# A change to a kernel

A Trainium2 kernel in Tile for eight cores. Each change is traced through the code before it is run; then its result is given, and at the end why.

## The inputs

From the reference program:

~~~python
kernel_name = 'mk_adaln_ffn_d2_seqx_r4_6b55d6'
~~~

The reference program's inputs, by name, type and shape, before any split over the cores:

~~~text
x: bfloat16 [16, 256, 512]
cond_2048: bfloat16 [16, 512]
L0_cond_rms_weight: bfloat16 [512]
L0_cond_Wk: bfloat16 [512, 512]
L0_cond_Wo: bfloat16 [512, 512]
L0_cond_ln_gamma: bfloat16 [512]
L0_cond_ln_beta: bfloat16 [512]
L0_ffn_w1: bfloat16 [2048, 512]
L0_ffn_w2: bfloat16 [2048, 512]
L0_ffn_w3: bfloat16 [512, 2048]
L1_ffn_Wr: bfloat16 [512, 8]
L1_ffn_We: bfloat16 [8, 512, 512]
L1_ffn_be: bfloat16 [8, 512]
~~~

## The kernel

This version passes the check below.

~~~python
from concourse import mybir
from concourse.masks import make_identity
F32 = mybir.dt.float32
BF16 = mybir.dt.bfloat16
F16 = mybir.dt.float16
U32 = mybir.dt.uint32
ALU = mybir.AluOpType
AF = mybir.ActivationFunctionType
AX = mybir.AxisListType
PE, DVE, ACT, POOL = mybir.EngineType.PE, mybir.EngineType.DVE, mybir.EngineType.Activation, mybir.EngineType.Pool
EIGHT = ("core_a", "core_b", "hbm")
GROUPS = [list(range(8))]
MAGIC = 1536.0
def input_shard_spec():
    return {
        "x": (EIGHT, None, None),
        "L0_ffn_w1": (EIGHT, None),
        "L0_ffn_w2": (EIGHT, None),
        "L0_ffn_w3": (None, EIGHT),
    }
def kernel(tc, ins, outs):
    nc = tc.nc
    x_d, cond_d = ins["x"], ins["cond_2048"]
    out_d = outs[0]
    V, S, G, T = nc.vector, nc.scalar, nc.gpsimd, nc.tensor
    with (
        tc.sbuf_pool(name="const", bufs=1) as cp,
        tc.sbuf_pool(name="work", bufs=2) as wp,
        tc.sbuf_pool(name="dual", bufs=2) as dp,
        tc.sbuf_pool(name="small", bufs=4) as sp,
        tc.psum_pool(name="pmm", bufs=4) as pmm,
        tc.psum_pool(name="ptr", bufs=2) as ptr,
        tc.psum_pool(name="pacc", bufs=2) as pacc,
    ):
        region = tc.manual_schedule(engines={PE, DVE, ACT, POOL})
        region.__enter__()
        st_cm = tc.sbuf_pool(name="start", bufs=1)
        stp = st_cm.__enter__()
        x_sb = cp.tile([128, 4, 512], BF16, name="x_sb")
        w12n = [stp.tile([128, 2, 512], BF16, name=f"w{k}n") for k in (1, 2)]
        w3n = stp.tile([128, 4, 256], BF16, name="w3n")
        wkn = stp.tile([128, 4, 512], BF16, name="wkn")
        won = stp.tile([128, 4, 512], BF16, name="won")
        condn = stp.tile([16, 512], BF16, name="condn")
        rmsn = stp.tile([4, 128], BF16, name="rmsn")
        gam = cp.tile([128, 512], BF16, name="gam")
        bet = cp.tile([128, 512], BF16, name="bet")
        wr = cp.tile([128, 4, 8], BF16, name="wr")
        be = cp.tile([8, 512], BF16, name="be")
        nc.sync.dma_start(out=x_sb[:], in_=x_d[:, :, :].rearrange("b (p t) c -> p b (t c)", t=2))
        nc.scalar.dma_start(out=condn[:], in_=cond_d[:, :])
        nc.scalar.dma_start(out=w12n[0][:], in_=ins["L0_ffn_w1"][:, :].rearrange("(j p) c -> p j c", p=128))
        nc.sync.dma_start(out=wkn[:], in_=ins["L0_cond_Wk"][:, :].rearrange("(a p) c -> p a c", p=128))
        nc.scalar.dma_start(out=w12n[1][:], in_=ins["L0_ffn_w2"][:, :].rearrange("(j p) c -> p j c", p=128))
        nc.sync.dma_start(out=rmsn[:], in_=ins["L0_cond_rms_weight"][:].rearrange("(a p) -> a p", p=128))
        nc.sync.dma_start(out=w3n[:], in_=ins["L0_ffn_w3"][:, :].rearrange("(a p) c -> p a c", p=128))
        nc.sync.dma_start(out=won[:], in_=ins["L0_cond_Wo"][:, :].rearrange("(a p) c -> p a c", p=128))
        nc.sync.dma_start(out=gam[:], in_=ins["L0_cond_ln_gamma"][:].partition_broadcast(128))
        nc.sync.dma_start(out=bet[:], in_=ins["L0_cond_ln_beta"][:].partition_broadcast(128))
        nc.sync.dma_start(out=wr[:], in_=ins["L1_ffn_Wr"][:, :].rearrange("(a p) e -> p a e", p=128))
        nc.sync.dma_start(out=be[:], in_=ins["L1_ffn_be"][:, :])
        sq = cp.tile([128, 512], BF16, name="sq")
        zb = stp.tile([128, 512], BF16, name="zb")
        V.memset(zb[:], 0.0)
        idb = cp.tile([128, 128], BF16, name="idb")
        make_identity(nc, idb[:])
        idh = cp.tile([128, 128], F16, name="idh")
        V.tensor_copy(idh[:], idb[:])
        id16 = cp.tile([16, 16], F32, name="id16")
        V.tensor_copy(id16[:], idb[0:16, 0:16])
        onesf = cp.tile([128, 128], F32, name="onesf")
        V.memset(onesf[:], 1.0)
        indf = cp.tile([128, 8], F32, name="indf")
        V.tensor_reduce(out=indf[:], in_=idb[:].rearrange("p (n k) -> p n k", k=16), axis=AX.X, op=ALU.add)
        ind = cp.tile([128, 8], BF16, name="ind")
        V.tensor_copy(ind[:], indf[:])
        mask2 = cp.tile([128, 64], BF16, name="mask2")
        V.tensor_tensor(out=mask2[:], in0=idb[:, 0:64], in1=idb[:, 64:128], op=ALU.add)
        iota8 = cp.tile([128, 8], F32, name="iota8")
        G.iota(iota8[:], pattern=[[1, 8]], base=0, channel_multiplier=0, allow_small_or_imprecise_dtypes=True)
        mhalf = cp.tile([128, 1], F32, name="mhalf")
        V.memset(mhalf[:], -0.5)
        coef = cp.tile([128, 8, 18], BF16, name="coef")
        V.memset(coef[:], 0.0)
        X = [cp.tile([128, 8, 136], BF16, name=f"X{b}") for b in range(2)]
        for b in range(2):
            V.memset(X[b][:, :, 0:8], 0.0)
        part = cp.tile([128, 3], F32, name="part")
        allpart = cp.tile([128, 8, 3], F32, name="allpart")
        w12 = [cp.tile([128, 8, 512], BF16, name=f"w12_{q}") for q in range(4)]
        w3 = [cp.tile([128, 8, 512], BF16, name=f"w3_{j}") for j in range(2)]
        sjs = [dp.tile([128, 2, 2, 4, 64], BF16, name="two") for j in range(2)]
        s12 = [sjs[q // 2][:, q % 2] for q in range(4)]
        s3 = [cp.tile([128, 512], BF16, name=f"s3_{j}") for j in range(2)]
        mw = cp.tile([128, 3], F32, name="mw")
        sw = cp.tile([128, 3], F32, name="sw")
        wq = [stp.tile([128, 2, 512], F16, name=f"wq{k}") for k in range(2)]
        w3q = stp.tile([128, 4, 256], F16, name="w3q")
        wkT = stp.tile([128, 4, 512], BF16, name="wkT")
        woT = stp.tile([128, 4, 512], BF16, name="woT")
        condT = cp.tile([128, 4, 16], F32, name="condT")
        qv = cp.tile([128, 4], F32, name="qv")
        W = cp.tile([128, 8, 18, 64], BF16, name="W")
        def bcast(cc, i, dst, src):
            cc.remote_dma_broadcast_einops(dst, src, remote_sem=cc.sems[i], repeat="R p c -> S p R c")
        def transpose_half(src, dst, hp, copy):
            pt = ptr.tile([128, 8, 128], BF16, name="tr")
            for h2 in range(2):
                for a in range(4):
                    T.transpose(pt[:, h2 * 4 + a], src[:, a, (2 * hp + h2) * 128:(2 * hp + h2 + 1) * 128], idb[:])
            copy(dst[:, 2 * hp:2 * hp + 2].rearrange("p a c -> p (a c)"), pt[:].rearrange("p a c -> p (a c)"))
        def rstd_pow(out, in_):
            G.tensor_tensor(out=out, in0=in_, in1=mhalf[0:out.shape[0], :], op=ALU.pow)
        def conv_weights(g, eng=G):
            eng.tensor_tensor(out=W[:, g], in0=mask2[:].unsqueeze(1).to_broadcast([128, 18, 64]),
                            in1=coef[:, g].unsqueeze(2).to_broadcast([128, 18, 64]), op=ALU.mult)
        cc_cm = tc.collective(replica_groups=GROUPS, shared_outs=[allpart[:], *[w[:] for w in w12], *[w[:] for w in w3]], sems=7)
        cc = cc_cm.__enter__()
        warm = pmm.tile([128, 512], F32, name="mm")
        def keep_warm(n):
            for _ in range(n):
                T.matmul(warm[:], lhsT=zb[:, 0:128], rhs=zb[:], start=True, stop=True)
        keep_warm(8)
        pbr = pacc.tile([128, 4, 16], F32, name="acc")
        for a in range(4):
            for b in range(2):
                for tt in range(2):
                    T.matmul(pbr[:, a, 8 * b:8 * b + 8], lhsT=x_sb[:, 2 * b + tt, a * 128:(a + 1) * 128], rhs=ind[:], start=(tt == 0), stop=(tt == 1))
        brf = stp.tile([128, 4, 16], F32, name="brf")
        V.tensor_copy(brf[:], pbr[:])
        br = stp.tile([128, 2, 4, 16], BF16, name="br")
        V.tensor_copy(br[:, 0], brf[:])
        V.tensor_tensor(out=br[:, 1], in0=brf[:], in1=br[:, 0], op=ALU.subtract)
        keep_warm(1)
        pcs = pacc.tile([128, 1024], BF16, name="acc")
        for a in range(4):
            T.transpose(pcs[:, a * 16:(a + 1) * 16], condn[:, a * 128:(a + 1) * 128], idb[0:16, 0:16])
        condn2 = woT[0:16, 2:4].rearrange("p a c -> p (a c)").rearrange("p (g s c) -> p g s c", g=8, s=2)
        for s in range(2):
            V.tensor_copy(condn2[:, :, s], condn[:].rearrange("p (g c) -> p g c", c=64))
        for g in range(8):
            T.transpose(pcs[:, 128 + 16 * g:144 + 16 * g], condn2[:, g].rearrange("p s c -> p (s c)"), idb[0:16, 0:16])
        V.tensor_copy(condT[:].rearrange("p a k -> p (a k)"), pcs[:, 0:64])
        taps = pcs[:, 128:256].rearrange("p (g k) -> p g k", k=16)
        V.tensor_copy(coef[0:64, :, 2:18], taps[0:64])
        V.tensor_copy(coef[64:128, :, 1:17], taps[64:128])
        conv_weights(0)
        conv_weights(1)
        S.activation(woT[:, 2 * 0:2 * 0 + 2], w12n[0][:], AF.Abs, accum_out=part[:, 0:1])
        transpose_half(wkn, wkT, 0, V.tensor_copy)
        transpose_half(wkn, wkT, 1, V.tensor_copy)
        S.activation(woT[:, 0:2], w12n[1][:], AF.Abs, accum_out=part[:, 1:2])
        V.tensor_reduce(out=part[:, 2:3], in_=w3n[:], axis=AX.XY, op=ALU.add, apply_absolute_value=True)
        bcast(cc, 0, allpart[:], part[:])
        pr = pacc.tile([128, 4], BF16, name="acc")
        T.transpose(pr[:], rmsn[:], idb[0:4, 0:4])
        keep_warm(3)
        V.tensor_tensor(out=qv[:], in0=pr[:], in1=condT[:, :, 1], op=ALU.mult)
        def project(wT):
            pk = pacc.tile([128, 4, 16], F32, name="acc")
            for kt in range(4):
                for i in range(2):
                    for a in range(4):
                        T.matmul(pk[:, kt], lhsT=wT[:, a, kt * 128:(kt + 1) * 128], rhs=br[:, i, a], start=(a + i == 0), stop=(a == 3 and i == 1))
            return pk
        pk = project(wkT)
        kqs = stp.tile([128, 2, 4, 16], F32, name="kqs")
        S.activation(kqs[:, 1], pk[:], AF.Square)
        V.tensor_tensor(out=kqs[:, 0], in0=pk[:], in1=qv[:].unsqueeze(2).to_broadcast([128, 4, 16]), op=ALU.mult)
        keep_warm(2)
        psc = pacc.tile([16, 2], F32, name="acc")
        for i in (1, 0):
            for kt in range(4):
                T.matmul(psc[:, i:i + 1], lhsT=kqs[:, i, kt], rhs=onesf[:, 0:1], start=(kt == 0), stop=(kt == 3))
        v16 = stp.tile([16, 3], F32, name="v16")
        V.tensor_scalar(out=v16[:, 0:1], in0=psc[:, 1:2], scalar1=1.0 / 512, scalar2=1e-6, op0=ALU.mult, op1=ALU.add)
        rstd_pow(v16[:, 1:2], v16[:, 0:1])
        V.tensor_tensor(out=v16[:, 2:3], in0=psc[:, 0:1], in1=v16[:, 1:2], op=ALU.mult)
        transpose_half(won, woT, 0, S.copy)
        transpose_half(won, woT, 1, V.tensor_copy)
        psb = pacc.tile([128, 16], F32, name="acc")
        T.matmul(psb[:], lhsT=v16[:, 2:3].to_broadcast([16, 128]), rhs=id16[:], start=True, stop=True)
        mx = stp.tile([128, 2], F32, name="mx")
        pb2 = psb[:].rearrange("p (b n) -> p b n", b=2)
        V.tensor_reduce(out=mx[:], in_=pb2, axis=AX.X, op=ALU.max)
        sc = stp.tile([128, 2, 8], F32, name="sc")
        V.tensor_tensor(out=sc[:], in0=pb2, in1=mx[:].unsqueeze(2).to_broadcast([128, 2, 8]), op=ALU.subtract)
        S.activation(sc[:], sc[:], AF.Exp)
        cc.wait_inc(cc.sems[0], 16, acquire=[allpart[:]])
        pm = pacc.tile([128, 24], F32, name="acc")
        T.matmul(pm[:], lhsT=onesf[:], rhs=allpart[:].rearrange("p r c -> p (r c)"), start=True, stop=True)
        V.tensor_reduce(out=mw[:], in_=pm[:].rearrange("p (r c) -> p c r", c=3), axis=AX.X, op=ALU.add)
        V.tensor_scalar(out=mw[:], in0=mw[:], scalar1=1.0 / (2048 * 512), scalar2=1e-5, op0=ALU.mult, op1=ALU.max)
        V.reciprocal(out=sw[:], in_=mw[:])
        def quant_w(dst, src, m):
            S.activation(dst, src, AF.Copy, scale=m, bias=MAGIC)
        def clip_w(dst):
            V.tensor_scalar(out=dst, in0=dst, scalar1=MAGIC - 1, scalar2=MAGIC + 1, op0=ALU.max, op1=ALU.min)
        for k in range(2):
            quant_w(wq[k][:, 0], w12n[k][:, 0], sw[:, k:k + 1])
        conv_weights(2)
        pP = project(woT)
        ssum = stp.tile([128, 2], F32, name="ssum")
        V.tensor_reduce(out=ssum[:], in_=sc[:], axis=AX.X, op=ALU.add)
        V.reciprocal(out=ssum[:], in_=ssum[:])
        at4 = stp.tile([128, 4, 16], F32, name="at4")
        V.tensor_tensor(out=at4[:], in0=pP[:], in1=sc[:].rearrange("p b n -> p (b n)").unsqueeze(1).to_broadcast([128, 4, 16]), op=ALU.mult)
        prf = stp.tile([128, 4, 2], F32, name="prf")
        V.tensor_reduce(out=prf[:], in_=at4[:].rearrange("p a (b n) -> p a b n", b=2), axis=AX.X, op=ALU.add)
        V.tensor_tensor(out=prf[:], in0=prf[:], in1=ssum[:].unsqueeze(1).to_broadcast([128, 4, 2]), op=ALU.mult)
        prh = stp.tile([128, 2, 4, 2], BF16, name="prh")
        V.tensor_copy(prh[:, 0], prf[:])
        V.tensor_tensor(out=prh[:, 1], in0=prf[:], in1=prh[:, 0], op=ALU.subtract)
        pproj = []
        def proj(b):
            pp = pacc.tile([128, 512], F32, name="acc")
            for a in range(4):
                for i in range(2):
                    T.matmul(pp[:, a * 128:(a + 1) * 128], lhsT=prh[:, i, a, b:b + 1].to_broadcast([128, 128]), rhs=idb[:], start=(i == 0), stop=(i == 1))
            pproj.append(pp)
        def trans12(j):
            for k in range(2):
                pt = ptr.tile([128, 8, 128], F16, name="tr")
                for it in range(4):
                    T.transpose(pt[:, it], wq[k][:, j, it * 128:(it + 1) * 128], idh[:])
                for u in range(2):
                    S.activation(s12[2 * j + u][:, k], pt[:, 0:4, u * 64:(u + 1) * 64], AF.Copy, bias=-MAGIC)
        def bcast12(j):
            for u in range(2):
                q = 2 * j + u
                bcast(cc, 1 + q, w12[q][:], s12[q].rearrange("p a b c -> p (a b c)"))
        def send3(j):
            pt = ptr.tile([128, 8, 128], F16, name="tr")
            for a in range(4):
                T.transpose(pt[:, a], w3q[:, a, j * 128:(j + 1) * 128], idh[:])
            S.activation(s3[j][:], pt[:, 0:4].rearrange("p a b -> p (a b)"), AF.Copy, bias=-MAGIC)
            bcast(cc, 5 + j, w3[j][:], s3[j][:])
        def quant_v(ss, d, name):
            v = sp.tile([128, 1], F32, name=f"{name}_v")
            V.tensor_scalar(out=v[:], in0=ss, scalar1=1.0 / d, scalar2=1e-6, op0=ALU.mult, op1=ALU.add)
            r = sp.tile([128, 1], F32, name=f"{name}_r")
            rstd_pow(r[:], v[:])
            return r
        def quant_m(r, mxv, name):
            dq = sp.tile([128, 1], F32, name=f"{name}_dq")
            V.tensor_scalar(out=dq[:], in0=mxv, scalar1=r[:], scalar2=1e-5, op0=ALU.mult, op1=ALU.max)
            V.tensor_scalar(out=dq[:], in0=dq[:], scalar1=1.0 / 127, scalar2=None, op0=ALU.mult)
            qm = sp.tile([128, 1], F32, name=f"{name}_qm")
            V.reciprocal(out=qm[:], in_=dq[:])
            V.tensor_tensor(out=qm[:], in0=qm[:], in1=r[:], op=ALU.mult)
            return qm, dq
        xqT, dq_x, qxs = {}, {}, {}
        def norm(t, late):
            z = wp.tile([128, 512], F32, name="z", bufs=4)
            (G if late else V).tensor_tensor(out=z[:], in0=x_sb[:, t], in1=pproj[t // 2][:], op=ALU.add)
            yield
            st = sp.tile([128, 6], F32, name="st")
            V.bn_stats(out=st[:], in_=z[:])
            mv = sp.tile([128, 2], F32, name="mv")
            V.bn_aggr(out=mv[:], in_=st[:])
            ve = sp.tile([128, 1], F32, name="ve")
            V.tensor_scalar(out=ve[:], in0=mv[:, 1:2], scalar1=1e-6, scalar2=None, op0=ALU.add)
            rs = sp.tile([128, 1], F32, name="rs")
            rstd_pow(rs[:], ve[:])
            yield
            if late:
                nb = sp.tile([128, 1], F32, name="nb")
                V.tensor_scalar(out=nb[:], in0=mv[:, 0:1], scalar1=rs[:], scalar2=-1.0, op0=ALU.mult, op1=ALU.mult)
                S.activation(z[:], z[:], AF.Identity, scale=rs[:], bias=nb[:])
                G.tensor_tensor(out=z[:], in0=z[:], in1=gam[:], op=ALU.mult)
                G.tensor_tensor(out=z[:], in0=z[:], in1=bet[:], op=ALU.add)
            else:
                V.scalar_tensor_tensor(out=z[:], in0=z[:], scalar=mv[:, 0:1], in1=gam[:], op0=ALU.subtract, op1=ALU.mult)
                yield
                V.scalar_tensor_tensor(out=z[:], in0=z[:], scalar=rs[:], in1=bet[:], op0=ALU.mult, op1=ALU.add)
            mz = sp.tile([128, 1], F32, name="mz")
            V.tensor_reduce(out=mz[:], in_=z[:], axis=AX.X, op=ALU.max, apply_absolute_value=True)
            ss = sp.tile([128, 1], F32, name="ssx")
            S.activation(sq[:], z[:], AF.Square, accum_out=ss[:])
            r = quant_v(ss[:], 512, "qx")
            yield
            qm, dq = quant_m(r, mz[:], "qx")
            qx = wp.tile([128, 512], F16, name="qx")
            if late:
                S.activation(qx[:], z[:], AF.Copy, scale=qm[:], bias=MAGIC)
            else:
                V.tensor_scalar(out=qx[:], in0=z[:], scalar1=qm[:], scalar2=MAGIC, op0=ALU.mult, op1=ALU.add)
            qxs[t] = qx
            dd = cp.tile([128, 2], F32, name=f"dd{t}")
            V.tensor_tensor(out=dd[:], in0=dq[:].to_broadcast([128, 2]), in1=mw[:, 0:2], op=ALU.mult)
            dq_x[t] = dd
            yield
        npt = {}
        def norm_t(t, part=None):
            if part in (None, 0):
                npt[t] = ptr.tile([128, 8, 128], F16, name="tr")
                for a in range(4):
                    T.transpose(npt[t][:, a], qxs[t][:, a * 128:(a + 1) * 128], idh[:])
            if part in (None, 1):
                xqT[t] = cp.tile([128, 4, 128], BF16, name=f"xqT{t}")
                V.tensor_scalar(out=xqT[t][:], in0=npt[t][:, 0:4], scalar1=MAGIC + 127, scalar2=-MAGIC, op0=ALU.min, op1=ALU.add)
        n0, n1, n2, n3 = (norm(t, t > 1) for t in range(4))
        clip_w(wq[0][:, 0])
        clip_w(wq[1][:, 0])
        proj(0)
        trans12(0)
        proj(1)
        bcast12(0)
        next(n0)
        pjs = cp.tile([128, 512], F32, name="pjs")
        S.copy(pjs[:], pproj[1][:])
        for k in range(2):
            quant_w(wq[k][:, 1], w12n[k][:, 1], sw[:, k:k + 1])
        next(n0)
        next(n0)
        next(n0)
        pp1, pproj[1] = pproj[1], pjs
        next(n2)
        next(n1)
        clip_w(wq[0][:, 1])
        clip_w(wq[1][:, 1])
        next(n0)
        norm_t(0, 0)
        trans12(1)
        bcast12(1)
        quant_w(w3q[:, 0:2], w3n[:, 0:2], sw[:, 2:3])
        quant_w(w3q[:, 2:4], w3n[:, 2:4], sw[:, 2:3])
        next(n3)
        next(n1)
        norm_t(0, 1)
        next(n1)
        clip_w(w3q[:])
        send3(0)
        send3(1)
        next(n1)
        next(n2)
        next(n1)
        next(n3)
        region.__exit__(None, None, None)
        region = tc.manual_schedule(engines={PE, POOL})
        region.__enter__()
        for q in range(4):
            cc.wait_inc(cc.sems[1 + q], 16, acquire=[w12[q][:]])
        for j in range(2):
            cc.wait_inc(cc.sems[5 + j], 16, acquire=[w3[j][:]])
        cc_cm.__exit__(None, None, None)
        st_cm.__exit__(None, None, None)
        we_cm = tc.sbuf_pool(name="experts", bufs=1)
        wep = we_cm.__enter__()
        we = [wep.tile([128, 4, 512], BF16, name=f"we{e}") for e in range(8)]
        for e in range(8):
            nc.sync.dma_start(out=we[e][:], in_=ins["L1_ffn_We"][e].rearrange("(a p) f -> p a f", p=128))
        x1 = cp.tile([128, 4, 512], BF16, name="x1")
        og = [cp.tile([128, 8, 512], BF16, name=f"og{t}") for t in range(4)]
        hs, mxs, sss, hT = {}, {}, {}, {}
        def up_init(t):
            hs[t] = wp.tile([128, 2, 2, 512], BF16, name="h")
            mxs[t] = sp.tile([128, 4], F32, name="mxc")
            sss[t] = sp.tile([128, 4], F32, name="ssc")
        def up(t, q):
            j, u = q // 2, q % 2
            h = hs[t]
            wv = w12[q][:].rearrange("p r (w i v) -> p r w i v", w=2, i=4)
            pa = pmm.tile([128, 512], F32, name="mm")
            for a in range(4):
                T.matmul(pa[:], lhsT=xqT[t][:, a], rhs=wv[:, :, 0, a], start=(a == 0), stop=(a == 3))
            pb = pmm.tile([128, 512], F32, name="mm")
            for a in range(4):
                T.matmul(pb[:], lhsT=xqT[t][:, a], rhs=wv[:, :, 1, a], start=(a == 0), stop=(a == 3))
            sl = wp.tile([128, 512], F32, name="z", bufs=4)
            S.activation(sl[:], pa[:], AF.Silu, scale=dq_x[t][:, 0:1])
            V.scalar_tensor_tensor(out=h[:, j, u], in0=pb[:], scalar=dq_x[t][:, 1:2], in1=sl[:], op0=ALU.mult, op1=ALU.mult)
            V.tensor_reduce(out=mxs[t][:, q:q + 1], in_=h[:, j, u], axis=AX.X, op=ALU.max, apply_absolute_value=True)
            S.activation(sq[:, 0:512], h[:, j, u], AF.Square, accum_out=sss[t][:, q:q + 1])
        dys = {}
        def quant_h(t):
            ss = sp.tile([128, 1], F32, name="ssh")
            V.tensor_reduce(out=ss[:], in_=sss[t][:], axis=AX.X, op=ALU.add)
            mh = sp.tile([128, 1], F32, name="mh")
            V.tensor_reduce(out=mh[:], in_=mxs[t][:], axis=AX.X, op=ALU.max)
            qm, dq = quant_m(quant_v(ss[:], 2048, "qh"), mh[:], "qh")
            dys[t] = sp.tile([128, 1], F32, name="dy")
            V.tensor_tensor(out=dys[t][:], in0=dq[:], in1=mw[:, 2:3], op=ALU.mult)
            qh = wp.tile([128, 2, 8, 2, 64], F16, name="qh")
            for j in range(2):
                V.tensor_scalar(out=qh[:, j].rearrange("p r u v -> p u r v"), in0=hs[t][:, j].rearrange("p u (r v) -> p u r v", r=8),
                                scalar1=qm[:], scalar2=MAGIC, op0=ALU.mult, op1=ALU.add)
            return qh
        hTs = {}
        def down_t(t, qh):
            hT = hTs[t] = wp.tile([128, 2, 8, 128], BF16, name="hT")
            for j in range(2):
                pt = ptr.tile([128, 8, 128], F16, name="tr")
                for r in range(8):
                    T.transpose(pt[:, r], qh[:, j, r].rearrange("p u v -> p (u v)"), idh[:])
                V.tensor_scalar(out=hT[:, j], in0=pt[:], scalar1=MAGIC + 127, scalar2=-MAGIC, op0=ALU.min, op1=ALU.add)
        def down_m(t):
            hT = hTs[t]
            py = pacc.tile([128, 512], F32, name="acc")
            for j in range(2):
                for r in range(8):
                    T.matmul(py[:], lhsT=hT[:, j, r], rhs=w3[j][:, r], start=(j + r == 0), stop=(j == 1 and r == 7))
            V.scalar_tensor_tensor(out=x1[:, t], in0=py[:], scalar=dys[t][:], in1=x_sb[:, t], op0=ALU.mult, op1=ALU.add)
        pX = {}
        def to_phase(t):
            b, tt = t // 2, t % 2
            if tt == 0:
                pX[b] = ptr.tile([128, 8, 128], BF16, name="tr")
            for g in range(8):
                T.transpose(pX[b][64 * tt:64 * tt + 64, g], x1[:, t, g * 64:(g + 1) * 64], idb[:])
            S.copy(X[b][64 * tt:64 * tt + 64, :, 8:136], pX[b][64 * tt:64 * tt + 64])
        def conv(b):
            xc = dp.tile([128, 4, 2, 128], BF16, name="two")
            for half in range(2):
                pc = pmm.tile([128, 4, 128], F32, name="mm")
                for gg in range(4):
                    g = 4 * half + gg
                    for d in range(9):
                        T.matmul(pc[:, gg], lhsT=W[:, g, 16 - 2 * d:18 - 2 * d].rearrange("p s c -> p (s c)"),
                                 rhs=X[b][:, g, 8 - d:136 - d], start=(d == 0), stop=(d == 8))
                pv = pc[:].rearrange("p (a g) c -> p a g c", g=2)
                for s in range(2):
                    for g2 in range(2):
                        o = xc[64 * g2:64 * g2 + 64, 2 * half:2 * half + 2, s]
                        i = pv[64 * (1 - s):64 * (1 - s) + 64, :, g2]
                        if (g2 + s) % 2 == 0:
                            S.copy(o, i)
                        else:
                            V.tensor_copy(o, i)
            return xc
        def router(t, xc):
            pl = pacc.tile([128, 8], F32, name="acc")
            for a in range(4):
                T.matmul(pl[:], lhsT=xc[:, a, t % 2], rhs=wr[:, a], start=(a == 0), stop=(a == 3))
            lg = sp.tile([128, 8], F32, name="lg")
            V.tensor_copy(lg[:], pl[:])
            v8 = sp.tile([128, 8], F32, name="v8")
            V.max(out=v8[:], in_=lg[:])
            i8 = sp.tile([128, 8], U32, name="i8")
            V.max_index(out=i8[:], in_max=v8[:], in_values=lg[:])
            gi = sp.tile([128, 4], F32, name="gi")
            V.tensor_copy(gi[:, 0:2], i8[:, 0:2])
            dl = sp.tile([128, 1], F32, name="dl")
            V.tensor_tensor(out=dl[:], in0=v8[:, 0:1], in1=v8[:, 1:2], op=ALU.subtract)
            th = sp.tile([128, 1], F32, name="th")
            S.activation(th[:], dl[:], AF.Tanh, scale=0.5)
            V.tensor_scalar(out=gi[:, 2:3], in0=th[:], scalar1=0.5, scalar2=0.5, op0=ALU.mult, op1=ALU.add)
            V.tensor_scalar(out=gi[:, 3:4], in0=th[:], scalar1=-0.5, scalar2=0.5, op0=ALU.mult, op1=ALU.add)
            g1 = sp.tile([128, 8], F32, name="g1")
            V.tensor_scalar(out=g1[:], in0=iota8[:], scalar1=gi[:, 0:1], scalar2=gi[:, 2:3], op0=ALU.is_equal, op1=ALU.mult)
            gt = cp.tile([128, 8], F32, name=f"gt{t}")
            V.tensor_scalar(out=gt[:], in0=iota8[:], scalar1=gi[:, 1:2], scalar2=gi[:, 3:4], op0=ALU.is_equal, op1=ALU.mult)
            V.tensor_tensor(out=gt[:], in0=gt[:], in1=g1[:], op=ALU.add)
            gb = sp.tile([128, 8], BF16, name="gb")
            V.tensor_copy(gb[:], gt[:])
            return gt, gb
        def gate_t(t, gb):
            pg = ptr.tile([8, 128], BF16, name="tr")
            T.transpose(pg[:], gb[:], idb[:])
            gT = cp.tile([8, 128], BF16, name=f"gT{t}")
            V.tensor_copy(gT[:], pg[:])
            return gT
        accs, outs_t = {}, {}
        def moe(t, xc, gt, experts, gb=None, c=slice(0, 512)):
            n = c.stop - c.start
            if t not in accs:
                accs[t] = wp.tile([128, 512], F32, name="macc")
                outs_t[t] = wp.tile([128, 512], BF16, name="o")
            acc, o = accs[t], outs_t[t]
            for e in experts:
                pe = pmm.tile([128, n], F32, name="mm")
                for a in range(4):
                    T.matmul(pe[:], lhsT=xc[:, a, t % 2], rhs=we[e][:, a, c], start=(a == 0), stop=(a == 3))
                V.scalar_tensor_tensor(out=(o[:, c] if e == 7 else acc[:, c]), in0=pe[:], scalar=gt[:, e:e + 1],
                                       in1=(x1[:, t, c] if e == 0 else acc[:, c]), op0=ALU.mult, op1=ALU.add)
                if e == 3:
                    if gb is not None:
                        gTs[t] = gate_t(t, gb)
                    pbe = pacc.tile([128, n], F32, name="acc")
                    T.matmul(pbe[:], lhsT=gTs[t][:], rhs=be[:, c], start=True, stop=True)
                    V.tensor_tensor(out=acc[:, c], in0=pbe[:], in1=acc[:, c], op=ALU.add)
        gTs = {}
        def store(co, i, t, c=slice(0, 512)):
            b, tt = t // 2, t % 2
            co.wait_inc(co.sems[i], 16, acquire=[og[t][:, :, c]])
            nc.sync.dma_start(out=out_d[:, :, c].rearrange("(r b) (p q) c -> b q p r c", b=2, q=2)[b, tt], in_=og[t][:, :, c])
        with tc.collective(replica_groups=GROUPS, shared_outs=[g[:] for g in og], sems=5, stream="out") as co:
            up_init(0)
            up_init(1)
            up(0, 0)
            next(n2)
            next(n3)
            up(0, 1)
            norm_t(1)
            up(1, 0)
            next(n2)
            next(n3)
            up(1, 1)
            up(0, 2)
            up(1, 2)
            norm_t(2)
            up(0, 3)
            q0 = quant_h(0)
            up(1, 3)
            q1 = quant_h(1)
            for g in range(3, 8):
                conv_weights(g)
            up_init(2)
            up(2, 0)
            norm_t(3)
            up(2, 1)
            down_t(0, q0)
            up(2, 2)
            down_m(0)
            down_t(1, q1)
            up(2, 3)
            q2 = quant_h(2)
            down_m(1)
            up_init(3)
            up(3, 0)
            to_phase(0)
            to_phase(1)
            up(3, 1)
            down_t(2, q2)
            xc0 = conv(0)
            down_m(2)
            gt0, gb0 = router(0, xc0)
            gt1, gb1 = router(1, xc0)
            up(3, 2)
            to_phase(2)
            up(3, 3)
            q3 = quant_h(3)
            moe(0, xc0, gt0, range(0, 5), gb0)
            down_t(3, q3)
            moe(0, xc0, gt0, range(5, 7))
            down_m(3)
            moe(0, xc0, gt0, range(7, 8))
            bcast(co, 0, og[0][:], outs_t[0][:])
            to_phase(3)
            moe(1, xc0, gt1, range(0, 2))
            xc1 = conv(1)
            moe(1, xc0, gt1, range(2, 4), gb1)
            gt2, gb2 = router(2, xc1)
            gt3, gb3 = router(3, xc1)
            moe(1, xc0, gt1, range(4, 8))
            bcast(co, 1, og[1][:], outs_t[1][:])
            moe(2, xc1, gt2, range(8), gb2)
            bcast(co, 2, og[2][:], outs_t[2][:])
            lo, hi = slice(0, 256), slice(256, 512)
            moe(3, xc1, gt3, range(8), gb3, lo)
            bcast(co, 3, og[3][:, :, lo], outs_t[3][:, lo])
            moe(3, xc1, gt3, range(8), None, hi)
            bcast(co, 4, og[3][:, :, hi], outs_t[3][:, hi])
            for t in range(3):
                store(co, t, t)
            store(co, 3, 3, lo)
            store(co, 4, 3, hi)
        we_cm.__exit__(None, None, None)
        region.__exit__(None, None, None)
~~~

## The check

Each version is built for the chip and then run in the instruction-level simulator with its race detector on. The run must end, and the outputs must be finite and agree with the reference within bounds. A version can fail by a data race, a semaphore race, a deadlock, NaN or inf, wrong values, a read of memory that it has not written, or a refusal by the build. The simulator fills memory that was never written with NaN and refuses most reads of bytes that still belong to an earlier tile. Tile gives a tile its slot at its first write; tiles of one tag take their slots in the order in which the code first writes them, while other ready work may be reordered; a deadlock over slots is found when the kernel is built. The race detector takes semaphore waits and drains, with what follows from them, as order. Queue order serves between TensorE's matmuls and transposes, except in the row-tile case below; on another engine it does not order a compute instruction's write after an earlier compute instruction's read, whatever the distance. It also counts as data races, when nothing orders them, two engines on one PSUM bank and 32-partition quadrant, reads included; two matmuls from different row tiles of one tiling mode into one bank and quadrant; and two Pool instructions in which different Q7 cores both read or both write the same 16 partitions, the cores being counted from each operand's start partition. A wait on an engine's compute instruction covers its earlier compute instructions. Most reads of SBUF or PSUM bytes last written under another tensor's name are refused, padding included.

## Change 1, to the kernel above

~~~diff
--- before.py
+++ after.py
@@ -229,11 +229,12 @@
             for u in range(2):
                 q = 2 * j + u
                 bcast(cc, 1 + q, w12[q][:], s12[q].rearrange("p a b c -> p (a b c)"))
+        w3_ready = {}
         def send3(j):
             pt = ptr.tile([128, 8, 128], F16, name="tr")
             for a in range(4):
                 T.transpose(pt[:, a], w3q[:, a, j * 128:(j + 1) * 128], idh[:])
-            S.activation(s3[j][:], pt[:, 0:4].rearrange("p a b -> p (a b)"), AF.Copy, bias=-MAGIC)
+            w3_ready[j] = S.activation(s3[j][:], pt[:, 0:4].rearrange("p a b -> p (a b)"), AF.Copy, bias=-MAGIC)
             bcast(cc, 5 + j, w3[j][:], s3[j][:])
         def quant_v(ss, d, name):
             v = sp.tile([128, 1], F32, name=f"{name}_v")
@@ -299,12 +300,41 @@
             if part in (None, 1):
                 xqT[t] = cp.tile([128, 4, 128], BF16, name=f"xqT{t}")
                 V.tensor_scalar(out=xqT[t][:], in0=npt[t][:, 0:4], scalar1=MAGIC + 127, scalar2=-MAGIC, op0=ALU.min, op1=ALU.add)
+        hs, mxs, sss, hT = {}, {}, {}, {}
+        def up_init(t):
+            hs[t] = wp.tile([128, 2, 2, 512], BF16, name="h")
+            mxs[t] = sp.tile([128, 4], F32, name="mxc")
+            sss[t] = sp.tile([128, 4], F32, name="ssc")
+        ups = {}
+        def up(t, q, post=True):
+            j, u = q // 2, q % 2
+            h = hs[t]
+            wv = w12[q][:].rearrange("p r (w i v) -> p r w i v", w=2, i=4)
+            pa = pmm.tile([128, 512], F32, name="mm")
+            for a in range(4):
+                T.matmul(pa[:], lhsT=xqT[t][:, a], rhs=wv[:, :, 0, a], start=(a == 0), stop=(a == 3))
+            pb = pmm.tile([128, 512], F32, name="mm")
+            for a in range(4):
+                T.matmul(pb[:], lhsT=xqT[t][:, a], rhs=wv[:, :, 1, a], start=(a == 0), stop=(a == 3))
+            ups[t, q] = pa, pb
+            if post:
+                up_post(t, q)
+        def up_post(t, q):
+            j, u = q // 2, q % 2
+            h = hs[t]
+            pa, pb = ups.pop((t, q))
+            sl = wp.tile([128, 512], F32, name="z", bufs=4)
+            S.activation(sl[:], pa[:], AF.Silu, scale=dq_x[t][:, 0:1])
+            V.scalar_tensor_tensor(out=h[:, j, u], in0=pb[:], scalar=dq_x[t][:, 1:2], in1=sl[:], op0=ALU.mult, op1=ALU.mult)
+            V.tensor_reduce(out=mxs[t][:, q:q + 1], in_=h[:, j, u], axis=AX.X, op=ALU.max, apply_absolute_value=True)
+            S.activation(sq[:, 0:512], h[:, j, u], AF.Square, accum_out=sss[t][:, q:q + 1])
         n0, n1, n2, n3 = (norm(t, t > 1) for t in range(4))
         clip_w(wq[0][:, 0])
         clip_w(wq[1][:, 0])
         proj(0)
         trans12(0)
         proj(1)
+        keep_warm(6)
         bcast12(0)
         next(n0)
         pjs = cp.tile([128, 512], F32, name="pjs")
@@ -314,31 +344,35 @@
         next(n0)
         next(n0)
         next(n0)
+        clip_w(wq[0][:, 1])
+        clip_w(wq[1][:, 1])
+        trans12(1)
+        keep_warm(3)
         pp1, pproj[1] = pproj[1], pjs
         next(n2)
-        next(n1)
-        clip_w(wq[0][:, 1])
-        clip_w(wq[1][:, 1])
         next(n0)
         norm_t(0, 0)
-        trans12(1)
+        keep_warm(2)
+        next(n1)
+        norm_t(0, 1)
         bcast12(1)
         quant_w(w3q[:, 0:2], w3n[:, 0:2], sw[:, 2:3])
         quant_w(w3q[:, 2:4], w3n[:, 2:4], sw[:, 2:3])
+        next(n1)
         next(n3)
         next(n1)
-        norm_t(0, 1)
+        clip_w(w3q[:])
         next(n1)
-        clip_w(w3q[:])
+        up_init(0)
+        up(0, 0, False)
         send3(0)
         send3(1)
-        next(n1)
         next(n2)
         next(n1)
-        next(n3)
         region.__exit__(None, None, None)
         region = tc.manual_schedule(engines={PE, POOL})
         region.__enter__()
+        up_post(0, 0)
         for q in range(4):
             cc.wait_inc(cc.sems[1 + q], 16, acquire=[w12[q][:]])
         for j in range(2):
@@ -349,29 +383,10 @@
         wep = we_cm.__enter__()
         we = [wep.tile([128, 4, 512], BF16, name=f"we{e}") for e in range(8)]
         for e in range(8):
-            nc.sync.dma_start(out=we[e][:], in_=ins["L1_ffn_We"][e].rearrange("(a p) f -> p a f", p=128))
+            ld = nc.sync.dma_start(out=we[e][:], in_=ins["L1_ffn_We"][e].rearrange("(a p) f -> p a f", p=128))
+            tc.add_manual_dep(ld.ins, w3_ready[1].ins.name, mybir.DependencyInfo(mybir.DependencyClass.Sync, mybir.DependencyReason.DATA), reason="expert loads follow the weight exchange")
         x1 = cp.tile([128, 4, 512], BF16, name="x1")
         og = [cp.tile([128, 8, 512], BF16, name=f"og{t}") for t in range(4)]
-        hs, mxs, sss, hT = {}, {}, {}, {}
-        def up_init(t):
-            hs[t] = wp.tile([128, 2, 2, 512], BF16, name="h")
-            mxs[t] = sp.tile([128, 4], F32, name="mxc")
-            sss[t] = sp.tile([128, 4], F32, name="ssc")
-        def up(t, q):
-            j, u = q // 2, q % 2
-            h = hs[t]
-            wv = w12[q][:].rearrange("p r (w i v) -> p r w i v", w=2, i=4)
-            pa = pmm.tile([128, 512], F32, name="mm")
-            for a in range(4):
-                T.matmul(pa[:], lhsT=xqT[t][:, a], rhs=wv[:, :, 0, a], start=(a == 0), stop=(a == 3))
-            pb = pmm.tile([128, 512], F32, name="mm")
-            for a in range(4):
-                T.matmul(pb[:], lhsT=xqT[t][:, a], rhs=wv[:, :, 1, a], start=(a == 0), stop=(a == 3))
-            sl = wp.tile([128, 512], F32, name="z", bufs=4)
-            S.activation(sl[:], pa[:], AF.Silu, scale=dq_x[t][:, 0:1])
-            V.scalar_tensor_tensor(out=h[:, j, u], in0=pb[:], scalar=dq_x[t][:, 1:2], in1=sl[:], op0=ALU.mult, op1=ALU.mult)
-            V.tensor_reduce(out=mxs[t][:, q:q + 1], in_=h[:, j, u], axis=AX.X, op=ALU.max, apply_absolute_value=True)
-            S.activation(sq[:, 0:512], h[:, j, u], AF.Square, accum_out=sss[t][:, q:q + 1])
         dys = {}
         def quant_h(t):
             ss = sp.tile([128, 1], F32, name="ssh")
@@ -428,12 +443,16 @@
                         else:
                             V.tensor_copy(o, i)
             return xc
+        pls = {}
         def router(t, xc):
-            pl = pacc.tile([128, 8], F32, name="acc")
+            b = t // 2
+            if t % 2 == 0:
+                pls[b] = pacc.tile([128, 2, 8], F32, name="acc")
+            pl = pls[b][:, t % 2]
             for a in range(4):
-                T.matmul(pl[:], lhsT=xc[:, a, t % 2], rhs=wr[:, a], start=(a == 0), stop=(a == 3))
+                T.matmul(pl, lhsT=xc[:, a, t % 2], rhs=wr[:, a], start=(a == 0), stop=(a == 3))
             lg = sp.tile([128, 8], F32, name="lg")
-            V.tensor_copy(lg[:], pl[:])
+            V.tensor_copy(lg[:], pl)
             v8 = sp.tile([128, 8], F32, name="v8")
             V.max(out=v8[:], in_=lg[:])
             i8 = sp.tile([128, 8], U32, name="i8")
@@ -473,9 +492,9 @@
                     T.matmul(pe[:], lhsT=xc[:, a, t % 2], rhs=we[e][:, a, c], start=(a == 0), stop=(a == 3))
                 V.scalar_tensor_tensor(out=(o[:, c] if e == 7 else acc[:, c]), in0=pe[:], scalar=gt[:, e:e + 1],
                                        in1=(x1[:, t, c] if e == 0 else acc[:, c]), op0=ALU.mult, op1=ALU.add)
-                if e == 3:
-                    if gb is not None:
-                        gTs[t] = gate_t(t, gb)
+                if e == 2 and gb is not None:
+                    gTs[t] = gate_t(t, gb)
+                if e == 6:
                     pbe = pacc.tile([128, n], F32, name="acc")
                     T.matmul(pbe[:], lhsT=gTs[t][:], rhs=be[:, c], start=True, stop=True)
                     V.tensor_tensor(out=acc[:, c], in0=pbe[:], in1=acc[:, c], op=ALU.add)
@@ -485,15 +504,14 @@
             co.wait_inc(co.sems[i], 16, acquire=[og[t][:, :, c]])
             nc.sync.dma_start(out=out_d[:, :, c].rearrange("(r b) (p q) c -> b q p r c", b=2, q=2)[b, tt], in_=og[t][:, :, c])
         with tc.collective(replica_groups=GROUPS, shared_outs=[g[:] for g in og], sems=5, stream="out") as co:
-            up_init(0)
             up_init(1)
-            up(0, 0)
+            up(0, 1)
+            norm_t(1)
+            next(n2)
+            up(1, 0)
+            next(n3)
             next(n2)
             next(n3)
-            up(0, 1)
-            norm_t(1)
-            up(1, 0)
-            next(n2)
             next(n3)
             up(1, 1)
             up(0, 2)
~~~

### Trace

1. Hunks in order.
 - `send3` keeps the ACT instruction in `w3_ready[j]`.
 - `up_init` and `up` move into the first region; `up` is split into matmuls (tag "mm") and `up_post` (tag "z", `hs`, `mxs`, `sss`).
 - `keep_warm(6)`, `(3)` and `(2)` are added, writing `warm`.
 - `clip_w(wq[k][:, 1])` and `trans12(1)` move earlier; the `next(n..)` calls and `norm_t(0, 1)` are reordered.
 - `up_init(0)` and `up(0, 0, False)` are placed before `send3(0)`; `up_post(0, 0)` follows the start of the second region.
 - The expert loads get a manual dependency on `w3_ready[1]`.
 - `router` puts two logits tiles into one PSUM tile `pls[b]`.
 - `moe` moves the gate transpose to e == 2 and the bias matmul to e == 6.
 - In the "out" collective, `up(0, 0)` goes away and the first `next` calls are reordered.

2. Generator counts. `n0` has five yields: calls are 1, then 3, then 1, so `qxs[0]` exists before `norm_t(0, 0)`. `n1` has five: after `keep_warm(2)`, after `quant_w`, after `next(n3)`, after `clip_w(w3q[:])`, and after the last region `next(n2)`; `norm_t(1)` comes later. `n2` (late) has four: two in the region, two in the collective before `norm_t(2)`. `n3` has four: one in the region, three in the collective. No StopIteration, and every `qxs[t]` exists before its transpose.

3. Tag "tr", two slots. The order is `trans12(0)` twice, `trans12(1)` twice, `npt[0]`, then `send3` twice. `trans12` reads its own tiles with ACT. `npt[0]` is read by `norm_t(0, 1)`, which stands before `send3(0)`. No tile is left open behind a later first write, so no cycle arises.

4. Is `wq[k][:, 1]` complete before `trans12(1)`? `quant_w(wq[k][:, 1], ...)` stands after `pjs`, before the three `next(n0)` calls; `clip_w` follows them and then `trans12(1)`. The order of write, clip, read is kept. `s12[2]` and `s12[3]` are written by it and sent later by `bcast12(1)`.

5. `keep_warm` writes `warm` from `zb`, in pool "start". `st_cm.__exit__` comes after every such call, and `warm` is held as the first "mm" slot. `pa` and `pb` of `up(0, 0)` take two further slots, so at most three of four are in use. `warm` is not touched afterwards. This closes.

6. Tag "z", four slots: `z` for n0, n2, n1, n3 fill them. `sl` of `up_post(0, 0)` is first written after `n0` is through, and `n1` is through as well at that point, so two slots are free while n2 and n3 are still open. `up(0, 1)` and `up(1, 0)` can use these two. Tag "qx", two slots: `qx2` and `qx3` follow `norm_t(0, 0)` and `norm_t(1)`, which release the earlier two.

7. What does `up(0, 0, False)` read? Its matmuls use `lhsT=xqT[t][:, a]` and `rhs=wv[:, :, 0, a]`, where `wv = w12[q][:].rearrange(...)`. `xqT[0]` is written by `norm_t(0, 1)` above. `w12[0]` is a shared output of the collective: `bcast(cc, 1 + q, w12[q][:], s12[q]...)` has each of the eight cores write its slice r into every core's `w12[0]`, with `remote_sem=cc.sems[1]`.

8. Where does this core learn that all eight slices have landed? The only lines are `cc.wait_inc(cc.sems[1 + q], 16, acquire=[w12[q][:]])` for q in 0..3. They stand after `region.__exit__`, after the new `region.__enter__` and after `up_post(0, 0)`. In the code before, `up(0, 0)` stood in the "out" collective, behind all those waits. Now its eight matmuls (a = 0..3 for `pa`, a = 0..3 for `pb`) stand before them in program order.

9. Could another wait order it? The only wait on `cc` above is `cc.wait_inc(cc.sems[0], 16, acquire=[allpart[:]])`, which covers `allpart` only, and each core's `part` is sent before its `w12` slices. A peer's `bcast12(0)` comes after that peer's `trans12(0)`, later than `sems[0]`, so that wait says nothing of `w12[0]`.

10. Could the local `bcast` supply the order? Even if the local send is tracked as a write to `w12[0]`, it stands for this core's own transfer. The other seven slices (512 columns each, `wv` spanning all eight r) are written by DMAs that other cores issue. No dependency among this core's instructions covers them. The Trainium skill's DMA page states that the full completion increment on the semaphore is what shows the data has landed; here nothing waits for `sems[1]` before the read.

11. Does PE program order help afterwards? `wait_inc` follows the matmuls in code order. An acquire that comes later can only place later reads behind the landing; it cannot bring earlier reads behind it. The remote writes and the PE reads of `w12[0]` are thus unordered on every schedule, whether or not the bytes happen to arrive in time. If a slice arrives later than the matmul, the read meets bytes that were never written; from bcast12(0) to the matmul lie all of n0, `trans12(1)` and `norm_t(0, 0)`, so the data may well have landed.

12. Manual dependency: `ld` comes after `w3_ready[1]`, an ACT instruction of the earlier region. It depends on `w3q` and PE transposes, none of which needs `we`. With the expert load as the waiting side, no cycle appears.

13. `router`: `pls[b]` is a [128, 2, 8] F32 tile, 64 bytes, in one bank. The four matmuls of t = 0 are finished before t = 1 starts; the Trainium skill's PSUM page says the first matmul's flag clears bits and not data, so the columns of t = 0 stay readable. The DVE copy of `pl` and the PE writes are on one tile, and Tile serializes two engines on one bank. This closes.

14. `moe`: `gTs[t]` is set at e == 2 in calls that carry `gb` (ranges 0..4, 2..3, 0..7), before e == 6. For the `hi` half of t = 3, `gTs[3]` exists from the `lo` call. The bias add to `acc` at e == 6 precedes e == 7, which reads `acc`. This closes.

15. Weighing. Steps 2 to 6 and 12 to 14 close. Steps 7 to 11 leave a certain fault: the matmuls of `up(0, 0, False)` read `w12[0]` with nothing between them and the remote writes of seven cores. The forecast is a data race on `w12[0]`, reported by the race detector. A read of unwritten bytes is the second possibility, should the matmul run before the slices land.

Verdict before the run: it fails with a data race (chance of passing: 4 in 100).

### Result

The version failed with a data race.

~~~text
concourse.bass_interp.WorkerRaceCondition: Worker process crashed during simulation: 1 (exit code 1), 2 (exit code 1), 3 (exit code 1), 4 (exit code 1), 5 (exit code 1), 6 (exit code 1), 7 (exit code 1), 8 (exit code 1)
Worker 1 raised bass_rust.RaceCondition: Multi-core race on w12_0_176: prior op issued by core 0, current op issued by core 0 (detected on core 0)
READ(w12_0_176) without proper synchronization with prior op WRITE(w12_0_176) that updates collective_1_88 to 2, but this READ only waited on collective_1_88 >= 0.
Prior Instruction I-452 :  PL RemoteDMABroadcastHostgenTriggerAnt wait:S[Activation_88]>=10 out=[dt.bfloat16@w12_0_176_set:[[4096, 128], [1, 4096]]] in=[dt.bfloat16@two_182_set:[[1024, 128], [1, 512]]] contiguous_bytes=1024 remote_sem=102 remote_sem_name=collective_1_88 local_sem_update=SyncUpdate(sync_type='semaphore', id=123, ant_name='DMAHOSTGEN2_88', update_mode='sem-add-imm', update_value=16, update_reg=None) src_stride_d=0 src_stride_i=262144 src_stride_j=0 dst_stride_s=1024 dst_stride_i=262144 dst_stride_j=0 dim_i=128 dim_j=1 dst_shared=False cce=0 cce_dtype=0 replica_group_size=8 port_ [cut]
Current Instruction I-549 :  PE Matmult wait:S[DMAHOSTGEN2_88]>=16 out=[dt.float32@mm_548_set:[[512, 128], [1, 512]]] in=[dt.bfloat16@w12_0_176_set:[[4096, 128], [512, 8], [1, 64]], dt.bfloat16@xqT0_518_set:[[512, 128], [1, 128]]] start_tensor_calc=True stop_tensor_calc=False tile_size=(128, 128) tile_position=(0, 0) ldweights=False  layer=timed_kernel
Prior Instruction Traceback:
File "kernel.py", line 338, in kernel
bcast12(0)
File "kernel.py", line 231, in bcast12
bcast(cc, 1 + q, w12[q][:], s12[q].rearrange("p a b c -> p (a b c)"))
File "kernel.py", line 105, in bcast
cc.remote_dma_broadcast_einops(dst, src, remote_sem=cc.sems[i], repeat="R p c -> S p R c")
~~~

## Trying a fix

Steps 7 to 11 found this fault. READ(w12_0_176) is I-549, a PE matmul of `up(0, 0, False)`; the prior WRITE is I-452, the send of `bcast12(0)`. I-549 waits only for DMAHOSTGEN2_88 >= 16, and for collective_1_88 >= 0, because the declaration of `cc.sems[1]` stands below it. That one declaration must move above the read.

~~~diff
--- before.py
+++ after.py
@@ -365,4 +365,5 @@
         next(n1)
         up_init(0)
+        cc.wait_inc(cc.sems[1], 16, acquire=[w12[0][:]])
         up(0, 0, False)
         send3(0)
@@ -374,5 +375,5 @@
         region.__enter__()
         up_post(0, 0)
-        for q in range(4):
+        for q in range(1, 4):
             cc.wait_inc(cc.sems[1 + q], 16, acquire=[w12[q][:]])
         for j in range(2):
~~~

The matmuls of `up(0, 0, False)` now wait for all 16 counts, two from each of eight senders. Each count is still declared once, since the loop starts at 1. Every core sends `bcast12(0)` before its own early matmuls, so no cycle between cores should arise. Reads of `w12[1]` to `w12[3]` remain behind their declarations. The remaining risk is a second fault hidden by the first, in the shared router bank or the reordered norms; both look ordered. Chance of passing: 87 in 100.

The patched version passed the check.

The run confirms that the patched version is clean under the check and that neither hunk adds a fault; neither was tested alone, and it was not run on a chip. It cures the fault: accesses of `w12[0]` below the moved declaration are newly bound, and what stands behind the early matmuls on PE waits with them. The early matmuls, `keep_warm` calls and reorderings of the change stay. No other printed read precedes its count, so nothing else needs mending.

## Why change 1 failed

The deciding rule is a settled fact about the tools: `cc.wait_inc` by default executes nothing where it stands and, of this core's accesses of the `acquire=` buffers, binds only the later ones. Before the change, `up(0, 0)` stood in the "out" collective, below the declaration of `cc.sems[1]`; the change put its matmuls above that declaration, so they waited for none of the counts.

On a chip the fault would do harm too (not run): nothing keeps PE from reading slices that peers have not yet pushed, and the Trainium skill's DMA page says that only the full increment shows the data has landed. Wrong sums would depend on timing.

The trace in hindsight. The forecast was right, by the right cause. Step 8 decided it, and step 11 noted that a later acquire cannot bind an earlier read.

The pair reported is core 0's own broadcast against core 0's own read. Step 10 left that local write open; the message settles it, since I-549's wait on the send's own semaphore, DMAHOSTGEN2_88, did not count as order.

The second possibility in step 15, unwritten bytes, was not what was reported. The patched version declares the count before the read and passes, which also bears out steps 12 to 14: the manual dependency, the shared router tile and the moved bias brought no second fault.

To carry over. When a change moves a consumer of a broadcast buffer whose slices peers push to an earlier place, check that the `cc.wait_inc` whose `acquire=` names that buffer still precedes the read in code order; a wait on the sender's own semaphore does not stand in for it.
